# Layer norm, context attention and a gated mixture of experts

A Trainium2 kernel in raw Bass, and a series of changes to it. Each change is traced through the code, then its result is given.

The kernel normalises each sample of `x`, attends to `ctx`, and combines a gate with the outputs of several expert networks. An opening part turns the weights and the context through PSUM and builds the key, value and bias operands. A main loop then runs over `SLOTS = B * NB` first-layer blocks, with the second layer `LAG` slots behind and side steps placed by `plan`. Products run on the tensor engine into eight named PSUM banks, most operands being split into a high and a low float32r part, while the scalar, vector and GpSimd engines evacuate and prepare data. All order between engines comes from explicit semaphores: in the opening the tensor engine counts on `s_prep`, the vector engine on `s_pv` and the scalar engine on `s_pa`, and `take` makes the tensor engine wait for a bank's last reader.

## The inputs

The reference program's inputs, by name, type and shape:

~~~text
x: float32 [8, 512, 256]
cond_1024: float32 [8, 256]
ctx_1024: float32 [8, 64, 256]
L0_xcond_ln_gamma: float32 [256]
L0_xcond_ln_beta: float32 [256]
L0_xcond_Wq: float32 [256, 256]
L0_xcond_Wk: float32 [256, 256]
L0_xcond_Wv: float32 [256, 256]
L0_xcond_router_W: float32 [768, 3]
L0_xcond_router_b: float32 [3]
L0_xcond_e_w1: float32 [3, 768, 512]
L0_xcond_e_b1: float32 [3, 512]
L0_xcond_e_w2: float32 [3, 512, 256]
L0_xcond_e_b2: float32 [3, 256]
L0_xcond_gate_w1: float32 [768, 256]
L0_xcond_gate_b1: float32 [256]
L0_xcond_gate_w2: float32 [256, 256]
L0_xcond_gate_b2: float32 [256]
L0_xcond_out_w: float32 [256, 256]
L0_xcond_out_b: float32 [256]
~~~

## The kernel

This version passes the check below. Parts that the changes do not touch are left out, as marked.

~~~python
from contextlib import ExitStack
import concourse.bass as bass
from concourse import mybir
F32 = mybir.dt.float32
F32R = mybir.dt.float32r
ALU = mybir.AluOpType
ACT = mybir.ActivationFunctionType
AX_X = mybir.AxisListType.X
PART = 128
LN_EPS = 1e-05
SPLIT_PASSES = ((0, 0), (0, 1), (1, 0))
HI, LO = 0, 1
def build(nc, x, cond, ctx, ln_gamma, ln_beta, Wq, Wk, Wv, router_W, router_b,
          e_w1, e_b1, e_w2, e_b2, gate_w1, gate_b1, gate_w2, gate_b2, out_w, out_b, out):
    B, T, H = x.shape
    NP = ctx.shape[1]
    E, _, R = e_w1.shape
    KC = H // PART
    NT = T // PART
    GB = H // PART
    EB = R // PART
    NB = GB + E * EB
    NCOL = NB * PART
    RP = 4
    TURN0 = 1
    NPAIR = B // 2
    assert 2 * NP == PART and B * NP == 512 and T == 512 and KC == 2
    FIRST = [0] + [GB + EB * e for e in range(E)]
    COUNT = [GB] + [EB] * E
    COLS = [slice(f * PART, (f + n) * PART) for f, n in zip(FIRST, COUNT)]
    NG = 1 + E
    GROUP_OF = [g for g in range(NG) for _ in range(COUNT[g])]
    FIRST_NORM = (2, 3)
    NORM_SLOTS = ((8, 13), (7, 9)) + (B - 2) * ((4, 9),)
    QUADS = 4
    QROWS = PART // QUADS
    assert QUADS * KC * QROWS == H
    LAG = 2
    SLOTS = B * NB
    EARLY = 2
    es = ExitStack()
    with es:
        def sb(name, shape, dt=F32):
            return es.enter_context(nc.sbuf_tensor(name, shape, dt))
        def sem(name):
            return es.enter_context(nc.semaphore(name))
        xn = sb("xn", [PART, NT, H])
        NJ = T // QROWS
# ... lines 49 to 54 left out
        VCOL = RP + NCOL
        VCOLS = [slice(RP + c.start if g else 0, RP + c.stop) for g, c in enumerate(COLS)]
# ... lines 57 to 60 left out
        SC = NP + 2 * RP
        qkr = sb("qkr", [PART, 2, KC, B, SC], F32R)
        HRING = 3
# ... lines 64 to 68 left out
        nxf_blocks = nxf[:, :, :].rearrange("p k (j b) -> p k j b", b=QROWS)
        soft = sb("soft", [NP, T])
        soft_blocks = soft[:, :].rearrange("p (j a) -> p j a", a=QROWS)
        logit_blocks = soft_blocks[0:QROWS, :, :]
        wfull = sb("wfull", [NP, T])
        vr = sb("vr", [PART, SC], F32R)
        wT = sb("wT", [PART, 2, T], F32R)
        b2o = sb("b2o", [PART, KC, E])
        gb2_half = sb("gb2_half", [PART, KC])
        p_bc12 = sb("p_bc12", [PART, E - 1, T])
        ident = sb("ident", [PART, PART])
        ones8 = sb("ones8", [8, PART])
        NROWS = NB + 4 * KC + E * KC + B * KC
        rows = hf[0:NROWS, 0, 0:PART]
        RK = 3 * KC
        router_rows = hf[0:RK, 0, PART:PART + E * PART]
        gw2_raw = hf[:, 1, :].rearrange("p (k n) -> p k n", k=GB)
        cols = sb("cols", [PART, NROWS])
        C_B1, C_GAMMA, C_BETA = 0, NB, NB + KC
        C_B2 = C_BETA + KC
        C_COND = C_B2 + E * KC
        C_GB2 = C_COND + B * KC
        C_OUTB = C_GB2 + KC
        zb = sb("zb", [PART, NB, B])
        wr = sb("wr", [PART, 3 * KC, RP])
        rb_bc = sb("rb_bc", [8, E])
        lb = sb("lb", [8, RP])
        lb_diag = sb("lb_diag", [8, B, RP])
        lb_bc = sb("lb_bc", [PART, B, RP])
        stats = sb("stats", [PART, NT, 6])
        mv = sb("mv", [PART, NT, 2])
# ... lines 100 to 111 left out
        xhat_dram = nc.dram_tensor("xhat_dram", [T, H], F32, kind="Internal").ap()
        prob_dram = nc.dram_tensor("prob_dram", [RP, T], F32, kind="Internal").ap()
        raw = ExitStack()
        w1v = raw.enter_context(nc.sbuf_tensor("w1v", [PART, KC, VCOL], F32))
        vT = raw.enter_context(nc.sbuf_tensor("vT", [PART, KC, B * NP], F32))
        STAGES = 3
        stage = raw.enter_context(nc.sbuf_tensor("stage", [PART, STAGES, KC, 512], F32))
        work = raw.enter_context(nc.sbuf_tensor("work", [PART, 5120], F32))
        ctx_raw = work[:, 0:1024].rearrange("p (t h) -> p t h", t=4)
        pT = work[:, 1024:2048].rearrange("p (k n) -> p k n", k=KC)
        wkT = work[:, 2048:2560].rearrange("p (k n) -> p k n", k=KC)
        gT = work[:, 2560:3072].rearrange("p (k n) -> p k n", k=KC)
        wv_raw = work[:, 3072:3584].rearrange("p (k n) -> p k n", k=KC)
        wq_raw = work[:, 3584:4096].rearrange("p (k n) -> p k n", k=KC)
        wk_raw = work[:, 4096:4608].rearrange("p (k n) -> p k n", k=KC)
        wqT = work[:, 4608:5120].rearrange("p (k n) -> p k n", k=KC)
        acc = work[:, 0:1024].rearrange("p (m t) -> p m t", m=KC)
        tg = work[:, 1024:2048].rearrange("p (m t) -> p m t", m=KC)
# ... lines 130 to 140 left out
        HI_STAGE = (None, 2, 0, 1)
        stage_hi = sb("stage_hi", [PART, STAGES, KC, 512], F32R)
        kept = sb("kept", [PART, 3584])
        work_hi = sb("work_hi", [PART, 5120 - 3584], F32R)
        VGATE = VCOLS[0].stop
        w1v_hi = [work_hi[:, 0:KC * VGATE].rearrange("p (k n) -> p k n", k=KC)] \
            + [stage_hi[:, i, :, :] for i in HI_STAGE[1:]]
        vT_hi = work_hi[:, KC * VGATE:KC * VGATE + KC * (B * NP - PART)] \
            .rearrange("p (k n) -> p k n", k=KC)
        VSPLITS = ("w1v1", "w1v3", "w1v2", "w1v0", "vT")
        VSPLIT = {n: i + 1 for i, n in enumerate(VSPLITS)}
        bank = [es.enter_context(nc.psum_tensor(f"bank{i}", [PART, 512], F32)) for i in range(8)]
        PAIR_BANK = (7, 7, 7, 7)
        FIRST_PAIR_BANK = (4, 3, 7, 7)
        B2_BANK = 6
        ZBIAS_BANK = (2, 5, 7, 7)
        ZB, AB, MB = (0, 1, 2), (3, 4, 5), (6, 7)
        LAST_BANK = MB[1]
        s_x = sem("s_x")
        s_x1w, s_x1r = sem("s_x1w"), sem("s_x1r")
        s_xhw, s_xhr, s_turn, s_xq = (sem(n) for n in ("s_xhw", "s_xhr", "s_turn", "s_xq"))
        s_pw, s_pbc, s_phc = sem("s_pw"), sem("s_pbc"), sem("s_phc")
        s_rows, s_eb2, s_ctx, s_wk, s_wq, s_wv = (sem(n) for n in ("s_rows", "s_eb2", "s_ctx", "s_wk", "s_wq", "s_wv"))
        s_wr, s_ow, s_owq, s_gw2 = (sem(n) for n in ("s_wr", "s_ow", "s_owq", "s_gw2"))
        s_w1v = [sem(f"s_w1v{c}") for c in range(NG)]
# ... lines 166 to 168 left out
        s_pool0 = sem("s_pool0")
        s_prep = sem("s_prep")
        s_warm = sem("s_warm")
        s_pv = sem("s_pv")
        s_pa = sem("s_pa")
        s_w1hi, s_w1lo = sem("s_w1hi"), sem("s_w1lo")
        s_gwhi, s_gwlo = sem("s_gwhi"), sem("s_gwlo")
# ... lines 176 to 201 left out
        def stage_of(kind, g):
            u = staged.index((kind, g))
            transfers = sum(1 if k == "c" else QUADS for k, _ in staged[u % STAGES:u + 1:STAGES])
            return u % STAGES, (s_stage[u % STAGES], 16 * transfers)
        FIRST_PLAN = {0: ["b2o", "ewT0"], 2: ["b2+", "rm_+"], 3: ["fold0", "shi2"], 4: ["px_", "zb2+", "slo2+", "ewT1+", "pr_"], 6: ["fold1", "split3", "ewT2"], 7: ["xt", "vwp3"], 8: ["fold2", "nx", "vsplit1"], 9: ["sc+", "zb3", "vsplit3"], 10: ["vsplit2"], 11: ["ex+", "wg"], 12: ["vr+", "whi+"], 13: ["wlo+"]}
        SECOND_PLAN = {0: ["lg_+"], 1: ["px_+"], 2: ["pr_", "vsplit0"], 3: ["vsplit4"], 4: ["nx"], 6: ["vwp0", "sc+"], 7: ["vwp1+"], 8: ["ex", "wg"], 9: ["vwp2+"], 10: ["vr", "wlo"], 11: ["whi", "vwp3"], 12: ["lg+"], 13: ["pr"]}
        THIRD_PLAN = {0: ["px_"], 2: ["nx"], 5: ["sc"], 7: ["wg"], 8: ["ex"], 9: ["wlo"], 10: ["whi", "vr"], 11: ["lg"],
                      12: ["pr"], 13: ["px"]}
        EVEN_PLAN = {2: ["nx"], 5: ["sc"], 7: ["wg"], 8: ["ex"], 9: ["wlo"], 10: ["whi", "vr"], 11: ["lg"], 12: ["pr"],
                     13: ["px"]}
        ODD_PLAN = {2: ["nx"], 3: ["vwp0"], 4: ["vwp1+"], 5: ["sc"], 7: ["vwp2", "wg"], 8: ["ex"], 9: ["wlo"],
                    10: ["whi", "vr"], 11: ["lg", "vwp3"], 12: ["pr"], 13: ["px"]}
        PLANS = (FIRST_PLAN, SECOND_PLAN, THIRD_PLAN)
        PE_STEPS = ("sc", "lg", "vwp", "b2", "fold", "zb")
        def plan(engine, b, j, when):
# ... lines 217 to 219 left out
            for now in at.get(j, ()) if nxt < B else ():
# ... lines 221 to 254 left out
                else:
                    early, late = ("post", "post") if inner and engine == "act" else \
                        ("mid", "mid") if inner else ("pre", "post")
                    steps += [(f, *args) for f in pre.get(engine, []) if when == early]
                    steps += [(f, *args) for f in post.get(engine, []) if when == late]
            if when == "post" and engine == "act" and j == GB + LAG - 1:
# ... lines 261 to 268 left out
                norm_slots = NORM_SLOTS[b]
                if b + 2 < B and j in norm_slots:
                    steps.append(("stats" if j == norm_slots[0] else "normalise", b + 2))
                if 1 <= b < B - 2 and j == NB - 1:
                    steps.append(("x_turn", b + 2))
                if b == 1 and j == 2:
                    steps.append(("x_turn", 2))
            return steps
        def run_plan(steps, engine, b, j, when):
            for name, *args in plan(engine, b, j, when):
                steps[name](*args)
        PREP = {n: i + 1 for i, n in enumerate(
            ("wkT", "wqT", "pT0", "pT1", "gT", "qk0", "cols", "qk1", "vT0", "vT1", "lb", "lb_bc"))}
        PV = {n: i + 1 for i, n in enumerate(("wkT", "pT0", "cols", "qk0", "qk1", "lb", "lb_bc"))}
        PA = {n: i + 1 for i, n in enumerate(("wqT", "pT1", "gT", "qk0", "qk1", "vT0", "vT1"))}
        def x_written(b):
            return (s_x1w, 16) if b == TURN0 else (s_xhw, 16 * (b - TURN0))
        def x_turned(b):
            return (s_x1r, 16 * QUADS) if b == TURN0 else (s_xhr, 16 * QUADS * (b - TURN0))
        def quad_rows(v):
            if len(v.shape) == 2:
                return v.rearrange("(q k a) n -> k q a n", k=KC, a=QROWS)
            return v.rearrange("(q k a) -> k q a", k=KC, a=QROWS)
        def quad_cols(m):
            return m.rearrange("p (q k a) -> p k q a", k=KC, a=QROWS)
        small = {"gate_b1": (C_B1, gate_b1.rearrange("(r c) -> r c", c=PART)),
                 "e_b1": (C_B1 + GB, e_b1.rearrange("e (i c) -> (e i) c", c=PART)),
                 "gamma": (C_GAMMA, quad_rows(ln_gamma)),
                 "beta": (C_BETA, quad_rows(ln_beta)),
# ... lines 298 to 300 left out
        ROW_LOADS = len(small) + 2
        def load_router(eng):
            eng.dma_start(router_rows[0:KC, :].rearrange("k (q c) -> k q c", q=QUADS),
                          router_W[0:H, :].rearrange("(q k a) e -> k q (a e)", k=KC, a=QROWS)).then_inc(s_rows, 16)
            eng.dma_start(router_rows[KC:RK, :], router_W[H:3 * H, :].rearrange("(k p) e -> k (p e)", p=PART))\
                .then_inc(s_rows, 16)
        def load_expert_bias(eng):
            src = e_b2.rearrange("e (q k a) -> k e q a", k=KC, a=QROWS)
            for k in range(KC):
                dst = rows[C_B2 + k * E:C_B2 + (k + 1) * E, :].rearrange("e (q a) -> e q a", a=QROWS)
                eng.dma_start(dst, src[k]).then_inc(s_eb2, 16)
        def load_rows(eng, name):
            first, src = small[name]
            dst = rows[first:first + src.shape[0], :]
            if len(src.shape) == 3:
                dst = dst.rearrange("k (q a) -> k q a", a=QROWS)
            eng.dma_start(dst, src).then_inc(s_rows, 16)
        def quad_view(tokens, q):
            cols = slice(q * (H // QUADS), (q + 1) * (H // QUADS))
            return tokens.rearrange("(j b) h -> b j h", b=QROWS)[:, :, cols]
        def half_tokens(m):
            return slice(m * NJ // KC, (m + 1) * NJ // KC)
        def quad_of(tile, q):
            return tile[q * QROWS:(q + 1) * QROWS, :, :]
# ... lines 325 to 340 left out
        def _(sp):
# ... lines 342 to 348 left out
            def load_xq(b):
                if b >= 1:
                    sp.wait_ge(s_out, 16 * QUADS * b)
                for q in range(QUADS):
                    sp.dma_start(quad_of(xq, q), quad_view(x[b], q)).then_inc(s_xq, 16)
            def store_p(b):
                sp.wait_ge(s_ph, b + 1)
                if b >= 1:
                    sp.wait_ge(s_pbc, 32 * b)
                sp.dma_start(prob_dram.rearrange("e (j b) -> (e j) b", b=QROWS).rearrange("(g c) b -> c g b", c=QROWS),
                             phT[:, :].rearrange("c (g b) -> c g b", b=QROWS)).then_inc(s_pw, 16)
# ... lines 360 to 368 left out
            def first_layer(g, part):
                w = gate_w1 if g == 0 else e_w1[g - 1]
                return w[part * H:(part + 1) * H, :]
            def square(w):
                return w.rearrange("(k p) n -> p k n", p=PART)
            def load_w1v(g):
                sp.dma_start(w1v[:, :, RP + COLS[g].start:RP + COLS[g].stop], square(first_layer(g, 1))).then_inc(s_w1v[g], 16)
# ... lines 376 to 407 left out
            sp.dma_start(wk_raw, Wk.rearrange("(p k) n -> p k n", p=PART)).then_inc(s_wk, 16)
            sp.dma_start(wq_raw, Wq.rearrange("(p k) n -> p k n", p=PART)).then_inc(s_wq, 16)
            load_x(0)
            sp.dma_start(wv_raw, square(Wv)).then_inc(s_wv, 16)
# ... lines 412 to 435 left out
            def store(b):
                sp.wait_ge(s_o, KC * (b + 1))
                for q in range(QUADS):
                    sp.dma_start(quad_view(out[b], q), quad_of(xq, q)).then_inc(s_out, 16)
            def store_half(b, m):
                sp.wait_ge(s_o, KC * b + m + 1)
                for q in range(QUADS // 2):
                    sp.dma_start(quad_view(out[b], q)[:, half_tokens(m), :],
                                 quad_of(xq, q)[:, half_tokens(m), :]).then_inc(s_out, 16)
# ... lines 445 to 473 left out
        def h_tile(s, part):
            return nx[:, (B - 2) % 2, part, 0, :] if s == SLOTS - 1 else h[:, s % HRING, part, :]
        @blk.tensor
        def _(pe):
            readers = {}
            def take(i, last_reader=None):
                if i in readers:
                    pe.wait_ge(*readers[i])
                readers[i] = last_reader
                return bank[i]
            def split_product(dst, pairs, first=True, last=True):
# ... lines 485 to 490 left out
                return mm
            def x_transpose(b):
                pe.wait_ge(s_xhat, b + 1)
                for k in range(KC):
                    dst = take(MB[k], (s_nf, KC * b + k + 1))
                    for t in range(NT):
                        mm = pe.transpose(dst[:, t:NT * PART:NT], xhat0[:, t, k * PART:(k + 1) * PART], ident[:, :])
                mm.then_inc(s_xT, 1)
# ... lines 499 to 510 left out
            def logits(b):
                pe.wait_ge(s_wT, b + 1)
                pe.wait_ge(s_vr, b + 1)
                pe.matmul(bank[MB[0]][0:SC, :], vr[:, :], wT[:, b % 2, :], start=False, stop=True,
                          skip_group_check=True).then_inc(s_lg, 1)
# ... lines 516 to 548 left out
            def anchor_product(g):
                i, arrived = stage_of("c", g)
                pe.wait_ge(*arrived)
                dst = take(ZBIAS_BANK[g], (s_zb, g + 1))
                for c in range(COUNT[g]):
                    for k in range(KC):
                        mm = pe.matmul(dst[:, c * B:(c + 1) * B], stage[:, i, k, c * PART:(c + 1) * PART],
                                       cols[:, C_COND + k:C_COND + B * KC:KC], start=k == 0, stop=k == KC - 1)
                mm.then_inc(s_zbc, 1)
            def b2_product():
                pe.wait_ge(s_owq, KC)
                pe.wait_ge(s_pv, PV["cols"])
                dst = take(B2_BANK, (s_b2o, 1))
                for m in range(KC):
                    for k in range(KC):
                        mm = pe.matmul(dst[:, m * E:(m + 1) * E], ow_raw[:, k, m * PART:(m + 1) * PART],
                                       cols[:, C_B2 + k * E:C_B2 + (k + 1) * E], start=k == 0, stop=k == KC - 1)
                mm.then_inc(s_b2p, 1)
            steps = {"sc": scores, "lg": logits, "vwp": pair_product,
                     "b2": b2_product, "fold": w2_fold, "zb": anchor_product}
            done = 0
            def prep(name, mm):
                nonlocal done
                done += 1
                assert PREP[name] == done
                mm.then_inc(s_prep, 1)
            def product(name, i, reader, lhs, rhs, n=B * NP, m=PART):
                dst = take(i, reader)
                for k in range(KC):
                    mm = pe.matmul(dst[0:m, 0:n], lhs(k), rhs(k), start=k == 0, stop=k == KC - 1)
                prep(name, mm)
            def turn(name, i, reader, raw):
                dst = take(i, reader)
                for j in range(KC):
                    for k in range(KC):
                        mm = pe.transpose(dst[:, j * H + k:(j + 1) * H:KC], raw[:, k, j * PART:(j + 1) * PART], ident[:, :])
                prep(name, mm)
            def keep_busy(n):
                for _ in range(n):
                    pe.matmul(bank[7][:, 0:2 * PART], warm[:, 0:PART], warm, start=True, stop=True)
            pe.wait_ge(s_warm, 1)
            keep_busy(12)
            pe.wait_ge(s_pool0, 2)
            pe.wait_ge(s_wk, 16)
            turn("wkT", 0, (s_pv, PV["wkT"]), wk_raw)
            pe.wait_ge(s_wq, 16)
            turn("wqT", 1, (s_pa, PA["wqT"]), wq_raw)
            keep_busy(3)
            pe.wait_ge(s_ctx, 16)
            for k in range(KC):
                dst = take(2 + k, (s_pv, PV["pT0"]) if k == 0 else (s_pa, PA["pT1"]))
                for t in range(4):
                    mm = pe.transpose(dst[:, t:4 * PART:4], ctx_raw[:, t, k * PART:(k + 1) * PART], ident[:, :])
                prep(f"pT{k}", mm)
            pe.wait_ge(s_pv, PV["wkT"])
            pe.wait_ge(s_pa, PA["wqT"])
            dst = take(4, (s_pa, PA["gT"]))
            for j in range(KC):
                for k in range(KC):
                    mm = pe.matmul(dst[:, j * H:(j + 1) * H], wkT[:, k, j * PART:(j + 1) * PART], wqT[:, k, :],
                                   start=k == 0, stop=k == KC - 1)
            prep("gT", mm)
            keep_busy(3)
            def keys(i):
                product(f"qk{i}", i, (s_pv, PV[f"qk{i}"]),
                        lambda j: gT[:, j, i * PART:(i + 1) * PART], lambda j: pT[:, j, :])
            def values(j):
                product(f"vT{j}", 2 + j, (s_pa, PA[f"vT{j}"]), lambda k: wv_raw[:, k, j * PART:(j + 1) * PART],
                        lambda k: pT[:, k, :])
            pe.wait_ge(s_pa, PA["gT"])
            pe.wait_ge(s_pv, PV["pT0"])
            pe.wait_ge(s_pa, PA["pT1"])
            keys(0)
            pe.wait_ge(s_rows, 16 * ROW_LOADS)
            pe.wait_ge(s_eb2, 16 * KC)
            dst = take(5, (s_pv, PV["cols"]))
            pe.transpose(dst[:, 0:NROWS], rows, ident[0:NROWS, 0:NROWS])
            for e in range(E):
                mm = pe.transpose(dst[:, NROWS + e * RK:NROWS + (e + 1) * RK], router_rows[:, e:E * PART:E],
                                  ident[0:RK, 0:RK])
            prep("cols", mm)
            keys(1)
            pe.wait_ge(s_wv, 16)
            values(0)
            x_transpose(0)
            values(1)
            pe.wait_ge(s_pv, PV["qk1"])
            pe.wait_ge(s_pool0, 7)
            scores(0)
            pe.wait_ge(s_pv, PV["cols"])
            product("lb", 5, (s_pv, PV["lb"]), lambda k: cols[:, C_COND + k:C_COND + B * KC:KC],
                    lambda k: wr[:, 2 * KC + k, :], n=RP, m=B)
            anchor_product(0)
            pe.wait_ge(s_pa, PA["vT1"])
            pair_product(0, 0)
            pair_product(0, 1)
            pe.wait_ge(s_pv, PV["lb"])
            prep("lb_bc", pe.matmul(take(5, (s_pv, PV["lb_bc"]))[:, 0:B * RP], ones8[:, :],
                                    lb_diag[:, :, :].rearrange("p b c -> p (b c)"), start=True, stop=True))
            def first_layer_nx(s):
# ... lines 649 to 656 left out
                if s == SLOTS - 1:
                    pe.wait_ge(s_h, 2 * (s - 2))
                dst = (bank[ZB[s % 3]] if s >= 3 else take(ZB[s % 3]))[:, :]
                block = slice(j * PART, (j + 1) * PART)
                split_product(dst, [(lambda part, k=k: w1n[:, part, k, block],
                                     lambda part, k=k: nx[:, b % 2, part, k, :]) for k in range(KC)], last=False)
            def first_layer_evidence(s):
                b, j = divmod(s, NB)
# ... lines 665 to 734 left out
                if LAG <= s < SLOTS - EB + LAG:
                    second_layer(s - LAG)
            last_group()
        def h_free(eng, s):
            b, j = divmod(s, NB)
            g = GROUP_OF[j]
            if j == FIRST[g] + COUNT[g] - 1:
                eng.wait_ge(s_acc, 2 * (NG * b + g + 1))
            else:
                eng.wait_ge(s_w2, s + 1 - (NG * b + g))
        @blk.scalar
        def _(act):
            act.dma_start(ctx_raw, ctx.rearrange("b q h -> (b q) h").rearrange("(p t) h -> p t h", p=PART))\
               .then_inc(s_ctx, 16)
            for name in small:
                load_rows(act, name)
            def nx_hi(b):
                for k in range(KC):
                    act.wait_ge(s_nf, KC * b + k + 1)
                    if b >= 2 and k == 0:
                        act.wait_ge(s_z, NB * (b - 1))
                    act.copy(nx[:, b % 2, HI, k, :], nxf[:, k, :]).then_inc(s_nhi, 1)
            def exp(b):
                act.wait_ge(s_d, b + 1)
                act.activation(soft[:, :], soft[:, :], ACT.Exp, scale=H ** -0.5).then_inc(s_e, 1)
            def w_hi(b):
                act.wait_ge(s_wc, b + 1)
                if b >= 2:
                    act.wait_ge(s_z, NB * (b - 1))
                act.copy(wT[0:NP, b % 2, :], wfull[:, :]).then_inc(s_whi, 1)
            def vr_copy(b):
                act.wait_ge(s_dup[0], 32 * (b + 1))
                if b >= 1:
                    act.wait_ge(s_lg, b)
                act.copy(vr[:, NP:SC].rearrange("p (a c) -> p a c", a=2), vw[:, :, 0:RP]).then_inc(s_vr, 1)
            def exp_router(b):
                act.wait_ge(s_d3, b + 1)
                act.activation(lge[:, :, :], lg[:, :, 0:E], ACT.Exp).then_inc(s_e3, 1)
            def pair_hi(pair, g):
                act.wait_ge(s_vwp, NG * pair + g + 1)
                if pair >= 1:
                    act.wait_ge(s_dup[g], 32 * 2 * pair)
                src = bank[(PAIR_BANK if pair else FIRST_PAIR_BANK)[g]]
                act.copy(vw_pair[:, HI, VCOLS[g]], src[:, 0:VCOLS[g].stop - VCOLS[g].start]).then_inc(s_phi, 1)
            def fold_hi(e):
                for i in range(2):
                    act.wait_ge(s_fold, 2 * e + i + 1)
                    act.copy(w2[:, HI, e * EB + 2 * i:e * EB + 2 * i + 2, :].rearrange("p i h -> p (i h)"),
                             bank[MB[i]][:, :]).then_inc(s_fhi, 1)
            def gate_tanh(b):
                if b == 0:
# ... lines 786 to 788 left out
                for m in range(KC):
                    u = 2 * NG * b + m
                    act.wait_ge(s_acc, u + 1)
                    act.activation(tg[:, m, :], bank[AB[u % 3]][:, :], ACT.Tanh, scale=0.5,
                                   bias=gb2_half[:, m:m + 1]).then_inc(s_tg, 1)
            def gate_factor(b):
                for m in range(KC):
                    act.wait_ge(s_tg, KC * b + m + 1)
                    act.activation(tg[:, m, :], tg[:, m, :], ACT.Copy, bias=1.0).then_inc(s_gate, 1)
            def w1_hi(g):
                i, arrived = stage_of("n", g)
                act.wait_ge(*arrived)
                act.copy(w1n[:, HI, :, COLS[g]], stage[:, i, :, 0:COUNT[g] * PART]).then_inc(s_w1hi, 1)
            def v_hi(n):
                if n == NG:
                    act.copy(vT_hi, vT[:, :, PART:]).then_inc(s_vhi, 1)
                    return
                if n == 0:
                    act.wait_ge(s_fold, 2 * E)
                else:
                    act.wait_ge(*{("n", 3): (s_w1lo, NG), ("c", 3): (s_zbc, NG), ("w2", 2): (s_ewT, E)}[
                        [p for i, p in enumerate(staged) if i % STAGES == HI_STAGE[n]][-1]])
                act.copy(w1v_hi[n], w1v[:, :, VCOLS[n]]).then_inc(s_vhi, 1)
            steps = {"v_hi": v_hi, "nx_hi": nx_hi, "exp": exp, "w_hi": w_hi, "vr_copy": vr_copy, "exp_router": exp_router,
                     "pair_hi": pair_hi, "fold_hi": fold_hi, "gate_tanh": gate_tanh, "gate_factor": gate_factor,
                     "w1_hi": w1_hi}
            def prep(name, dst, i):
                act.wait_ge(s_prep, PREP[name])
                act.copy(dst, bank[i][:, :]).then_inc(s_pa, 1)
            def keys_hi(i):
                act.wait_ge(s_prep, PREP[f"qk{i}"])
                act.copy(qkr[:, HI, i, :, 0:NP], bank[i][:, :].rearrange("p (b n) -> p b n", b=B)).then_inc(s_pa, 1)
            prep("wqT", wqT.rearrange("p k n -> p (k n)"), 1)
            load_router(act)
            prep("pT1", pT[:, 1, :], 3)
            act.wait_ge(s_prep, PREP["gT"])
            for j in range(KC):
                ins = act.copy(gT[:, j, :].rearrange("p (k q a) -> p k q a", k=KC, a=QROWS),
                               quad_cols(bank[4][:, j * H:(j + 1) * H]))
            ins.then_inc(s_pa, 1)
            keys_hi(0)
            keys_hi(1)
            nx_hi(0)
            prep("vT0", vT[:, 0, :], 2)
            w1_hi(0)
            prep("vT1", vT[:, 1, :], 3)
            pair_hi(0, 0)
            exp(0)
            pair_hi(0, 1)
            w1_hi(1)
            act.wait_ge(s_gw2, 16)
            for k in range(GB):
                act.copy(gw2[:, HI, k, :].rearrange("p (m q a) -> p m q a", m=KC, a=QROWS), quad_cols(gw2_raw[:, k, :]))\
                   .then_inc(s_gwhi, 1)
            w_hi(0)
            vr_copy(0)
            pair_hi(0, 2)
            for s in range(SLOTS):
                b, j = divmod(s, NB)
                run_plan(steps, "act", b, j, "pre")
                if b == 0 and j == FIRST[GROUP_OF[j]]:
                    act.wait_ge(s_zb, GROUP_OF[j] + 1)
                if s == 1:
                    act.wait_ge(s_gwlo, GB)
                act.wait_ge(s_z, s + 1)
                if s >= 2:
                    act.wait_ge(s_hlo, s - 1)
                z = bank[ZB[s % 3]][:, :]
                act.activation(hf[:, s % 2, :], z, ACT.Silu, bias=zb[:, j, b:b + 1]).then_inc(s_h, 1)
                if HRING <= s < SLOTS - 1:
                    h_free(act, s - HRING)
                act.activation(h_tile(s, HI), z, ACT.Silu, bias=zb[:, j, b:b + 1]).then_inc(s_h, 1)
                run_plan(steps, "act", b, j, "post")
            for m in range(KC):
# ... lines 863 to 867 left out
        def _(dve):
            chain = 0
            def link(ins):
                nonlocal chain
                chain += 1
                ins.then_inc(s_vc, 1)
                dve.wait_ge(s_vc, chain)
            def stats_of(b):
                dve.wait_ge(s_x, 16 * (b + 1))
                for t in range(NT):
                    ins = dve.bn_stats(stats[:, t, :], xn[:, t, :])
                link(ins)
                for t in range(NT):
                    ins = dve.bn_aggr(mv[:, t, :], stats[:, t, :])
                link(ins)
                if b >= 1:
                    dve.wait_ge(s_rstd, b)
                dve.tensor_scalar(ve[:, :], mv[:, :, 1], LN_EPS, None, ALU.add).then_inc(s_ve, 1)
            def normalise(b):
                dve.wait_ge(s_rstd, b + 1)
                if b == 1:
                    dve.wait_ge(s_xT, 1)
                for t in range(NT):
                    src, dst = xn[:, t, :], xn[:, t, :]
                    if b < TURN0:
                        src = quad_cols(src)
                        dst = xhat0[:, t, :].rearrange("p (k q a) -> p k q a", k=KC, a=QROWS)
                    ins = dve.tensor_scalar(dst, src, mv[:, t, 0:1], rstd[:, t:t + 1], ALU.subtract, ALU.mult)
                ins.then_inc(s_xhat, 1)
            def affine(b, k, src):
                dve.tensor_scalar(nxf[:, k, :], src, cols[:, C_GAMMA + k:C_GAMMA + k + 1],
                                  cols[:, C_BETA + k:C_BETA + k + 1], ALU.mult, ALU.add).then_inc(s_nf, 1)
            def nx_full(b):
                dve.wait_ge(s_xT, b + 1)
                if b >= 1:
                    dve.wait_ge(s_nhi, KC * b)
                    dve.wait_ge(s_nlo, KC * b)
                for k in range(KC):
                    affine(b, k, bank[MB[k]][:, :])
# ... lines 907 to 914 left out
            def y_turn(b):
                dve.wait_ge(s_y, KC * (b + 1))
                dve.transpose(quad_blocks, acc_blocks).then_inc(s_yq, 1)
            def nx_lo(b):
                if b >= 2:
                    dve.wait_ge(s_z, NB * (b - 1))
                for k in range(KC):
                    dve.wait_ge(s_nhi, KC * b + k + 1)
                    dve.tensor_tensor(nx[:, b % 2, LO, k, :], nxf[:, k, :],
                                      nx[:, b % 2, HI, k, :].bitcast(F32), ALU.subtract).then_inc(s_nlo, 1)
            def over_last(v, n):
                return v.unsqueeze(2).broadcast_to([v.shape[0], NJ, n])
            def both_halves(kind, op):
                link(dve.tensor_copy(upper_red[:, kind, :], part_red[QROWS:NP, kind, :]))
                link(dve.tensor_tensor(whole_red[0:QROWS, kind, :], part_red[0:QROWS, kind, :], upper_red[:, kind, :], op))
            def score_max(b):
                dve.wait_ge(s_sc, b + 1)
                link(dve.transpose(soft[:, :], bank[MB[0]][0:NP, :]))
                link(dve.tensor_reduce(part_red[:, 0, :], soft_blocks, AX_X, ALU.max))
                both_halves(0, ALU.max)
                link(dve.tensor_copy(whole_red[QROWS:NP, 0, :], whole_red[0:QROWS, 0, :]))
                dve.tensor_tensor(soft_blocks, soft_blocks, over_last(whole_red[:, 0, :], QROWS),
                                  ALU.subtract).then_inc(s_d, 1)
# ... lines 938 to 945 left out
            def w_lo(b):
                if b >= 2:
                    dve.wait_ge(s_z, NB * (b - 1))
                dve.wait_ge(s_whi, b + 1)
                dve.tensor_tensor(wT[NP:PART, b % 2, :], wfull[:, :], wT[0:NP, b % 2, :].bitcast(F32),
                                  ALU.subtract).then_inc(s_wT, 1)
            def logit_turn(b):
                dve.wait_ge(s_lg, b + 1)
                dve.transpose(soft[0:QROWS, :], bank[MB[0]][NP:NP + QROWS, :]).then_inc(s_lgq, 1)
            def router_max(b):
                dve.wait_ge(s_lgq, b + 1)
# ... lines 957 to 974 left out
            def pair_lo(pair, g):
                dve.wait_ge(s_phi, NG * pair + g + 1)
                src = bank[(PAIR_BANK if pair else FIRST_PAIR_BANK)[g]]
                dve.tensor_tensor(vw_pair[:, LO, VCOLS[g]], src[:, 0:VCOLS[g].stop - VCOLS[g].start],
                                  vw_pair[:, HI, VCOLS[g]].bitcast(F32), ALU.subtract).then_inc(s_plo, 1)
# ... lines 980 to 993 left out
            def w1_lo(g):
                i, _ = stage_of("n", g)
                dve.wait_ge(s_w1hi, g + 1)
                dve.tensor_tensor(w1n[:, LO, :, COLS[g]], stage[:, i, :, 0:COUNT[g] * PART],
                                  w1n[:, HI, :, COLS[g]].bitcast(F32), ALU.subtract).then_inc(s_w1lo, 1)
# ... lines 999 to 1025 left out
            done = 0
            def prep(name, ins):
                nonlocal done
                done += 1
                assert PV[name] == done
                ins.then_inc(s_pv, 1)
            def prep_copy(name, dst, i, n=512):
                dve.wait_ge(s_prep, PREP[name])
                prep(name, dve.tensor_copy(dst, bank[i][:, 0:n]))
            def keys_lo(i):
                dve.wait_ge(s_pa, PA[f"qk{i}"])
                src = bank[i][:, :].rearrange("p (b n) -> p b n", b=B)
                prep(f"qk{i}", dve.tensor_tensor(qkr[:, LO, i, :, 0:NP], src, qkr[:, HI, i, :, 0:NP].bitcast(F32),
                                                 ALU.subtract))
            def gate_lo():
                for k in range(GB):
                    dve.wait_ge(s_gwhi, k + 1)
                    hi, lo = (gw2[:, part, k, :].rearrange("p (m q a) -> p m q a", m=KC, a=QROWS) for part in (HI, LO))
                    dve.tensor_tensor(lo, quad_cols(gw2_raw[:, k, :]), hi.bitcast(F32), ALU.subtract)                       .then_inc(s_gwlo, 1)
            dve.memset(warm.bitcast(F32), 0.0).then_inc(s_warm, 1)
            dve.memset(ones8[:, :], 1.0)
            dve.memset(ph[:, :], 0.0)
            dve.memset(vr[:, :].bitcast(F32), 0.0)
            link(dve.memset(lb[:, :], 0.0))
            prep_copy("wkT", wkT.rearrange("p k n -> p (k n)"), 0)
            prep_copy("pT0", pT[:, 0, :], 2)
            stats_of(0)
            dve.wait_ge(s_prep, PREP["cols"])
            dve.wait_ge(s_pool0, 3)
            dve.tensor_copy(cols[:, :], bank[5][:, 0:NROWS])
            prep("cols", dve.tensor_copy(wr[:, :, 0:E],
                                         bank[5][:, NROWS:NROWS + E * RK].rearrange("p (e k) -> p k e", k=RK)))
            normalise(0)
            keys_lo(0)
            keys_lo(1)
            dve.wait_ge(s_pv, PV["cols"])
            nx_full(0)
            nx_lo(0)
            w1_lo(0)
            score_max(0)
            dve.wait_ge(s_wr, 16)
            dve.wait_ge(s_prep, PREP["lb"])
            link(dve.tensor_tensor(lb[:, 0:E], bank[5][0:8, 0:E], rb_bc[:, :], ALU.add))
            dve.wait_ge(s_pool0, 2)
            prep("lb", dve.tensor_tensor(lb_diag[:, :, :], ident[0:8, 0:B].unsqueeze(2).broadcast_to([8, B, RP]),
                                         lb[:, :].unsqueeze(1).broadcast_to([8, B, RP]), ALU.mult))
            pair_lo(0, 0)
            z_bias(0)
            prep_copy("lb_bc", lb_bc[:, :, :].rearrange("p b c -> p (b c)"), 5, B * RP)
            weights(0)
            pair_lo(0, 1)
# ... lines 1077 to 1082 left out
            def expert(b, g, m, dst, weight):
                u = 2 * (NG * b + g) + m
                dve.wait_ge(s_acc, u + 1)
                dve.scalar_tensor_tensor(dst[:, m, :], bank[AB[u % 3]][:, :], b2o[:, m, g - 1:g], weight,
                                         ALU.add, ALU.mult).then_inc(s_comb, 1)
            def first_expert(b, m):
                if b == 0:
                    dve.wait_ge(s_b2o, 1)
                dve.wait_ge(s_pbc, 32 * (b + 1))
                expert(b, 1, m, acc, p_bc[0])
            def second_expert(b, m):
                if b == B - 1:
                    dve.wait_ge(s_tgq, m + 1)
                expert(b, 2, m, tmp, tg[:, m, :] if b == B - 1 else p_bc[1])
            def third_expert(b, m):
                dve.wait_ge(s_tgp, KC * b + m + 1)
                dve.wait_ge(s_pair, KC * b + m + 1)
                expert(b, E, m, tmp, tgp[m])
            def add_base(b):
                for m in range(KC):
                    dve.wait_ge(s_base, KC * b + m + 1)
                    dve.wait_ge(s_comb, 2 * (E * b + E - 1) + m + 1)
                    dve.tensor_tensor(acc[:, m, :], acc[:, m, :], tmp[:, m, :], ALU.add).then_inc(s_y, 1)
            def last_turn(src):
                link(dve.transpose(quad_blocks, src))
            def first_done():
                dve.wait_ge(s_base, KC * B)
                dve.wait_ge(s_o, KC * (B - 1))
                last_turn(acc_blocks)
            def second_done():
                dve.wait_ge(s_comb, 2 * (E * (B - 1) + 2))
                last_turn(tmp_blocks)
            def add_turned(m=None):
                dve.wait_ge(s_xq, 16 * QUADS * B)
                tokens = slice(0, NJ) if m is None else half_tokens(m)
                link(dve.tensor_tensor(xq[:, tokens, :], xq[:, tokens, :], quad[:, tokens, :], ALU.add))
            def last_expert():
                b = B - 1
                u = 2 * (NG * b + E)
                for i, (m, js) in enumerate(((0, slice(0, NJ)), (1, half_tokens(0)), (1, half_tokens(1)))):
# ... lines 1123 to 1133 left out
                    else:
                        ins.then_inc(s_o, 1)
            for s in range(SLOTS + LAG):
                b, j = divmod(s, NB)
# ... lines 1138 to 1173 left out
        def _(pool):
            def reciprocal_std(b):
                pool.wait_ge(s_ve, b + 1)
                if b >= 1:
                    pool.wait_ge(s_xhat, b)
                pool.tensor_tensor(rstd[:, :], ve[:, :], minus_half[:, :], ALU.pow).then_inc(s_rstd, 1)
# ... lines 1180 to 1213 left out
            reciprocal_std(0)
            pool.wait_ge(s_pv, PV["cols"])
            pool.tensor_copy(w1v[:, :, 0:RP], wr[:, KC:2 * KC, :]).then_inc(s_pool0, 1)
            wr_nx = wr[:, 0:KC, :].unsqueeze(2).broadcast_to([PART, KC, B, RP])
# ... lines 1218 to 1222 left out
            pool.tensor_tensor(qkr[:, LO, :, :, router], wr_nx, qkr[:, HI, :, :, router].bitcast(F32),
                               ALU.subtract).then_inc(s_pool0, 1)
            pool.wait_ge(s_pv, PV["qk1"])
            pool.dma_start(gw2_raw, gate_w2.rearrange("(k p) n -> p k n", p=PART)).then_inc(s_gw2, 16)
            pool.wait_ge(s_prep, PREP["vT1"])
            for k in range(KC):
                pool.dma_start(ow_in[:, k, :], quad_rows(out_w)[k]).then_inc(s_ow, 16)
            pool.wait_ge(s_ow, 16 * KC)
            pool.wait_ge(s_prep, PREP["wqT"])
            for k in range(KC):
                pool.tensor_copy(ow_raw[:, k, :].rearrange("p (m q a) -> p m q a", m=KC, a=QROWS),
                                 quad_cols(ow_in[:, k, :])).then_inc(s_owq, 1)
            reciprocal_std(1)
            turn_x(pool, 1)
# ... lines 1237 to 1251 left out
_INS = ["x", "cond_1024", "ctx_1024", "L0_xcond_ln_gamma", "L0_xcond_ln_beta", "L0_xcond_Wq", "L0_xcond_Wk",
# ... lines 1253 to 1255 left out
def kernel(**inputs):
# ... lines 1257 to 1262 left out
    for name in _INS:
        a = _np.ascontiguousarray(inputs[name])
        arrays[f"in_{name}_dram"] = a
        args.append(nc.dram_tensor(f"in_{name}_dram", a.shape, _mybir.dt.from_np(a.dtype), kind="ExternalInput").ap())
    shape = tuple(inputs["x"].shape)
    args.append(nc.dram_tensor("out_0_dram", shape, _mybir.dt.float32, kind="ExternalOutput").ap())
# ... lines 1269 to 1272 left out
~~~

## The check

Each version is built for the chip and then run in the instruction-level simulator with its race detector on. The run must end, and the outputs must be finite and agree with the reference within bounds. A version can fail by a data race (a PSUM bank conflict among them), a semaphore race, a deadlock, NaN or inf, wrong values, a read of memory that it has not written, or a refusal by the build. The simulator fills memory that was never written with NaN and refuses most reads of bytes that still belong to an earlier tile.

## Change 1, to the kernel above

~~~diff
--- before.py
+++ after.py
@@ -278,9 +278,9 @@
             for name, *args in plan(engine, b, j, when):
                 steps[name](*args)
         PREP = {n: i + 1 for i, n in enumerate(
-            ("wkT", "wqT", "pT0", "pT1", "gT", "qk0", "cols", "qk1", "vT0", "vT1", "lb", "lb_bc"))}
+            ("wkT", "wqT", "pT0", "pT1", "gT0", "gT1", "cols", "qk0", "qk1", "vT0", "vT1", "lb", "lb_bc"))}
         PV = {n: i + 1 for i, n in enumerate(("wkT", "pT0", "cols", "qk0", "qk1", "lb", "lb_bc"))}
-        PA = {n: i + 1 for i, n in enumerate(("wqT", "pT1", "gT", "qk0", "qk1", "vT0", "vT1"))}
+        PA = {n: i + 1 for i, n in enumerate(("wqT", "pT1", "gT0", "gT1", "qk0", "qk1", "vT0", "vT1"))}
         def x_written(b):
             return (s_x1w, 16) if b == TURN0 else (s_xhw, 16 * (b - TURN0))
         def x_turned(b):
@@ -587,13 +587,13 @@
                 for _ in range(n):
                     pe.matmul(bank[7][:, 0:2 * PART], warm[:, 0:PART], warm, start=True, stop=True)
             pe.wait_ge(s_warm, 1)
-            keep_busy(12)
+            keep_busy(11)
             pe.wait_ge(s_pool0, 2)
             pe.wait_ge(s_wk, 16)
             turn("wkT", 0, (s_pv, PV["wkT"]), wk_raw)
             pe.wait_ge(s_wq, 16)
             turn("wqT", 1, (s_pa, PA["wqT"]), wq_raw)
-            keep_busy(3)
+            keep_busy(2)
             pe.wait_ge(s_ctx, 16)
             for k in range(KC):
                 dst = take(2 + k, (s_pv, PV["pT0"]) if k == 0 else (s_pa, PA["pT1"]))
@@ -602,23 +602,18 @@
                 prep(f"pT{k}", mm)
             pe.wait_ge(s_pv, PV["wkT"])
             pe.wait_ge(s_pa, PA["wqT"])
-            dst = take(4, (s_pa, PA["gT"]))
+            dst = take(4, (s_pa, PA["gT1"]))
             for j in range(KC):
                 for k in range(KC):
                     mm = pe.matmul(dst[:, j * H:(j + 1) * H], wkT[:, k, j * PART:(j + 1) * PART], wqT[:, k, :],
                                    start=k == 0, stop=k == KC - 1)
-            prep("gT", mm)
-            keep_busy(3)
+                prep(f"gT{j}", mm)
             def keys(i):
                 product(f"qk{i}", i, (s_pv, PV[f"qk{i}"]),
                         lambda j: gT[:, j, i * PART:(i + 1) * PART], lambda j: pT[:, j, :])
             def values(j):
                 product(f"vT{j}", 2 + j, (s_pa, PA[f"vT{j}"]), lambda k: wv_raw[:, k, j * PART:(j + 1) * PART],
                         lambda k: pT[:, k, :])
-            pe.wait_ge(s_pa, PA["gT"])
-            pe.wait_ge(s_pv, PV["pT0"])
-            pe.wait_ge(s_pa, PA["pT1"])
-            keys(0)
             pe.wait_ge(s_rows, 16 * ROW_LOADS)
             pe.wait_ge(s_eb2, 16 * KC)
             dst = take(5, (s_pv, PV["cols"]))
@@ -627,10 +622,13 @@
                 mm = pe.transpose(dst[:, NROWS + e * RK:NROWS + (e + 1) * RK], router_rows[:, e:E * PART:E],
                                   ident[0:RK, 0:RK])
             prep("cols", mm)
+            pe.wait_ge(s_pv, PV["pT0"])
+            pe.wait_ge(s_pa, PA["gT1"])
+            keys(0)
             keys(1)
+            x_transpose(0)
             pe.wait_ge(s_wv, 16)
             values(0)
-            x_transpose(0)
             values(1)
             pe.wait_ge(s_pv, PV["qk1"])
             pe.wait_ge(s_pool0, 7)
@@ -744,10 +742,15 @@
                 eng.wait_ge(s_w2, s + 1 - (NG * b + g))
         @blk.scalar
         def _(act):
+            early = ("gate_b1", "e_b1")
+            for name in early:
+                load_rows(act, name)
             act.dma_start(ctx_raw, ctx.rearrange("b q h -> (b q) h").rearrange("(p t) h -> p t h", p=PART))\
                .then_inc(s_ctx, 16)
+            load_router(act)
             for name in small:
-                load_rows(act, name)
+                if name not in early:
+                    load_rows(act, name)
             def nx_hi(b):
                 for k in range(KC):
                     act.wait_ge(s_nf, KC * b + k + 1)
@@ -819,13 +822,11 @@
                 act.wait_ge(s_prep, PREP[f"qk{i}"])
                 act.copy(qkr[:, HI, i, :, 0:NP], bank[i][:, :].rearrange("p (b n) -> p b n", b=B)).then_inc(s_pa, 1)
             prep("wqT", wqT.rearrange("p k n -> p (k n)"), 1)
-            load_router(act)
             prep("pT1", pT[:, 1, :], 3)
-            act.wait_ge(s_prep, PREP["gT"])
             for j in range(KC):
-                ins = act.copy(gT[:, j, :].rearrange("p (k q a) -> p k q a", k=KC, a=QROWS),
-                               quad_cols(bank[4][:, j * H:(j + 1) * H]))
-            ins.then_inc(s_pa, 1)
+                act.wait_ge(s_prep, PREP[f"gT{j}"])
+                act.copy(gT[:, j, :].rearrange("p (k q a) -> p k q a", k=KC, a=QROWS),
+                         quad_cols(bank[4][:, j * H:(j + 1) * H])).then_inc(s_pa, 1)
             keys_hi(0)
             keys_hi(1)
             nx_hi(0)
@@ -1056,10 +1057,10 @@
             prep("cols", dve.tensor_copy(wr[:, :, 0:E],
                                          bank[5][:, NROWS:NROWS + E * RK].rearrange("p (e k) -> p k e", k=RK)))
             normalise(0)
+            dve.wait_ge(s_pv, PV["cols"])
+            nx_full(0)
             keys_lo(0)
             keys_lo(1)
-            dve.wait_ge(s_pv, PV["cols"])
-            nx_full(0)
             nx_lo(0)
             w1_lo(0)
             score_max(0)
~~~

The change splits the `gT` product into separately announced halves `gT0` and `gT1` in bank 4, reorders the opening work on three engines, issues the router load earlier and trims `keep_busy`. Two things are to be checked: whether the tensor engine's write of the second half and the scalar engine's read of the first never meet in `bank[4]`, and whether the reordered waits on `s_prep`, `s_pv` and `s_pa` can all be met.

`dst = take(4, (s_pa, PA["gT1"]))` runs once, before the loop over `j`. For `j` = 0 the tensor engine writes columns 0 to 255 of bank 4, and `prep(f"gT{j}", mm)` raises `s_prep` to 5. It goes straight on to columns 256 to 511 of the same bank, with no `pe.wait_ge` between the halves. The scalar engine passes `act.wait_ge(s_prep, PREP[f"gT{j}"])` at 5 and reads columns 0 to 255 on all 128 partitions, while the `gT1` matmuls are covered only by count 6.

Disjoint columns do not separate the two. The Trainium skill's page "PSUM — Partial Sum Buffer" states that two engines on one bank and quadrant at once collide, whichever bytes they touch. The first copy therefore races with the second half's writes.

The waits can be met: each engine's steps follow `PREP`, `PV` and `PA`. `nx_full(0)` needs `s_xT`, which `x_transpose(0)` raises before the tensor engine waits for `PV["qk1"]`. The unordered use of `bank[4]` breaks the version.

Verdict: it fails with a data race.

Result: the version failed with a data race.

~~~text
PsumBankConflict: PSUM bank conflict (core 0): Activation READ(bank4) and the earlier PE WRITE(bank4) both use PSUM bank 4, partitions 0-31, and nothing orders them: the earlier instruction is PE instruction #33 and engine Activation is only synchronized with PE instructions through #31. Two engines may not access one 2048-byte PSUM bank within the same 32-partition quadrant at the same time, reads included and whether or not their bytes overlap (here partitions 0-127 on PE and 0-127 on Activation): the bank is one single-ported RAM per partition and the hardware does not arbitrate. On trn2 the NEFF runs to completion and NRT reports TRAINIUM_NC_ERROR_TYPE_PSUM_COLLISION (NRT_EXEC_COMPLETED_WITH_ERR, code 1004), a colliding read can return corrupted data and a colliding Activation or DVE write is mostly dropped; measured for every pairing of a PE write, an Activation read or write and a DVE read or write in one block, clean across quadrants and across banks. Order the two with a semaphore wait, or put them on different banks. (neuron-cc's scheduler fences such pairs, in a pass concourse does not run; Tile serializes the accesses to each PSUM bank.)
[cut]
~~~

## Change 2, to the kernel above

~~~diff
--- before.py
+++ after.py
@@ -150,6 +150,7 @@
         VSPLITS = ("w1v1", "w1v3", "w1v2", "w1v0", "vT")
         VSPLIT = {n: i + 1 for i, n in enumerate(VSPLITS)}
         bank = [es.enter_context(nc.psum_tensor(f"bank{i}", [PART, 512], F32)) for i in range(8)]
+        GT_BANK = (4, 6)
         PAIR_BANK = (7, 7, 7, 7)
         FIRST_PAIR_BANK = (4, 3, 7, 7)
         B2_BANK = 6
@@ -278,9 +279,9 @@
             for name, *args in plan(engine, b, j, when):
                 steps[name](*args)
         PREP = {n: i + 1 for i, n in enumerate(
-            ("wkT", "wqT", "pT0", "pT1", "gT", "qk0", "cols", "qk1", "vT0", "vT1", "lb", "lb_bc"))}
+            ("wkT", "wqT", "pT0", "pT1", "gT0", "gT1", "cols", "qk0", "qk1", "vT0", "vT1", "lb", "lb_bc"))}
         PV = {n: i + 1 for i, n in enumerate(("wkT", "pT0", "cols", "qk0", "qk1", "lb", "lb_bc"))}
-        PA = {n: i + 1 for i, n in enumerate(("wqT", "pT1", "gT", "qk0", "qk1", "vT0", "vT1"))}
+        PA = {n: i + 1 for i, n in enumerate(("wqT", "pT1", "gT0", "gT1", "qk0", "qk1", "vT0", "vT1"))}
         def x_written(b):
             return (s_x1w, 16) if b == TURN0 else (s_xhw, 16 * (b - TURN0))
         def x_turned(b):
@@ -593,7 +594,7 @@
             turn("wkT", 0, (s_pv, PV["wkT"]), wk_raw)
             pe.wait_ge(s_wq, 16)
             turn("wqT", 1, (s_pa, PA["wqT"]), wq_raw)
-            keep_busy(3)
+            keep_busy(2)
             pe.wait_ge(s_ctx, 16)
             for k in range(KC):
                 dst = take(2 + k, (s_pv, PV["pT0"]) if k == 0 else (s_pa, PA["pT1"]))
@@ -602,23 +603,18 @@
                 prep(f"pT{k}", mm)
             pe.wait_ge(s_pv, PV["wkT"])
             pe.wait_ge(s_pa, PA["wqT"])
-            dst = take(4, (s_pa, PA["gT"]))
             for j in range(KC):
+                dst = take(GT_BANK[j], (s_pa, PA[f"gT{j}"]))
                 for k in range(KC):
-                    mm = pe.matmul(dst[:, j * H:(j + 1) * H], wkT[:, k, j * PART:(j + 1) * PART], wqT[:, k, :],
+                    mm = pe.matmul(dst[:, 0:H], wkT[:, k, j * PART:(j + 1) * PART], wqT[:, k, :],
                                    start=k == 0, stop=k == KC - 1)
-            prep("gT", mm)
-            keep_busy(3)
+                prep(f"gT{j}", mm)
             def keys(i):
                 product(f"qk{i}", i, (s_pv, PV[f"qk{i}"]),
                         lambda j: gT[:, j, i * PART:(i + 1) * PART], lambda j: pT[:, j, :])
             def values(j):
                 product(f"vT{j}", 2 + j, (s_pa, PA[f"vT{j}"]), lambda k: wv_raw[:, k, j * PART:(j + 1) * PART],
                         lambda k: pT[:, k, :])
-            pe.wait_ge(s_pa, PA["gT"])
-            pe.wait_ge(s_pv, PV["pT0"])
-            pe.wait_ge(s_pa, PA["pT1"])
-            keys(0)
             pe.wait_ge(s_rows, 16 * ROW_LOADS)
             pe.wait_ge(s_eb2, 16 * KC)
             dst = take(5, (s_pv, PV["cols"]))
@@ -627,10 +623,13 @@
                 mm = pe.transpose(dst[:, NROWS + e * RK:NROWS + (e + 1) * RK], router_rows[:, e:E * PART:E],
                                   ident[0:RK, 0:RK])
             prep("cols", mm)
+            pe.wait_ge(s_pv, PV["pT0"])
+            pe.wait_ge(s_pa, PA["gT1"])
+            keys(0)
             keys(1)
+            x_transpose(0)
             pe.wait_ge(s_wv, 16)
             values(0)
-            x_transpose(0)
             values(1)
             pe.wait_ge(s_pv, PV["qk1"])
             pe.wait_ge(s_pool0, 7)
@@ -744,10 +743,15 @@
                 eng.wait_ge(s_w2, s + 1 - (NG * b + g))
         @blk.scalar
         def _(act):
+            early = ("gate_b1", "e_b1")
+            for name in early:
+                load_rows(act, name)
             act.dma_start(ctx_raw, ctx.rearrange("b q h -> (b q) h").rearrange("(p t) h -> p t h", p=PART))\
                .then_inc(s_ctx, 16)
+            load_router(act)
             for name in small:
-                load_rows(act, name)
+                if name not in early:
+                    load_rows(act, name)
             def nx_hi(b):
                 for k in range(KC):
                     act.wait_ge(s_nf, KC * b + k + 1)
@@ -819,13 +823,11 @@
                 act.wait_ge(s_prep, PREP[f"qk{i}"])
                 act.copy(qkr[:, HI, i, :, 0:NP], bank[i][:, :].rearrange("p (b n) -> p b n", b=B)).then_inc(s_pa, 1)
             prep("wqT", wqT.rearrange("p k n -> p (k n)"), 1)
-            load_router(act)
             prep("pT1", pT[:, 1, :], 3)
-            act.wait_ge(s_prep, PREP["gT"])
             for j in range(KC):
-                ins = act.copy(gT[:, j, :].rearrange("p (k q a) -> p k q a", k=KC, a=QROWS),
-                               quad_cols(bank[4][:, j * H:(j + 1) * H]))
-            ins.then_inc(s_pa, 1)
+                act.wait_ge(s_prep, PREP[f"gT{j}"])
+                act.copy(gT[:, j, :].rearrange("p (k q a) -> p k q a", k=KC, a=QROWS),
+                         quad_cols(bank[GT_BANK[j]][:, 0:H])).then_inc(s_pa, 1)
             keys_hi(0)
             keys_hi(1)
             nx_hi(0)
@@ -1056,10 +1058,10 @@
             prep("cols", dve.tensor_copy(wr[:, :, 0:E],
                                          bank[5][:, NROWS:NROWS + E * RK].rearrange("p (e k) -> p k e", k=RK)))
             normalise(0)
+            dve.wait_ge(s_pv, PV["cols"])
+            nx_full(0)
             keys_lo(0)
             keys_lo(1)
-            dve.wait_ge(s_pv, PV["cols"])
-            nx_full(0)
             nx_lo(0)
             w1_lo(0)
             score_max(0)
~~~

The change computes the two halves of `gT` in separate banks named by `GT_BANK`, announces each on its own, reorders the opening work on three engines and shortens one `keep_busy`. Two things are to be checked: whether the new order of steps matches `PREP`, `PV` and `PA` with every wait reachable, and whether bank 6 is free of the `gT1` read before `x_transpose(0)` writes it.

The tensor engine calls `prep` for `wkT`, `wqT`, `pT0`, `pT1`, `gT0`, `gT1`, `cols`, `qk0`, `qk1`, `vT0`, `vT1`, `lb`, `lb_bc`, counts 1 to 13 as in `PREP`. Before `keys(0)` it needs `s_pv` at 2 and `s_pa` at 4, and those steps wait for `s_prep` no higher than 6. `load_router(act)` now precedes the scalar engine's first wait, and each name of `small` is loaded once, so `s_rows` fills. On the vector engine `normalise(0)` raises `s_xhat`, `x_transpose(0)` answers with `s_xT`, and `nx_full(0)` proceeds. The tensor engine asks for `PV["qk1"]` only after `values(1)`, so no circle forms.

For `j` = 1, `take(GT_BANK[j], (s_pa, PA[f"gT{j}"]))` records `s_pa` at 4 as the reader of bank 6. The scalar copy of that half raises `s_pa` to 4 on completion. The next `take` of bank 6 is in `x_transpose(0)`, through `MB[0]`, and waits for that count. The first copy reads bank 4 while the second product fills bank 6, a different bank.

Verdict: it passes the check.

Result: the version passed the check.

## Change 3, on top of change 2

~~~diff
--- before.py
+++ after.py
@@ -78,6 +78,7 @@
         p_bc12 = sb("p_bc12", [PART, E - 1, T])
         ident = sb("ident", [PART, PART])
         ones8 = sb("ones8", [8, PART])
+        silu_of_one = sb("silu_of_one", [8, 1])
         NROWS = NB + 4 * KC + E * KC + B * KC
         rows = hf[0:NROWS, 0, 0:PART]
         RK = 3 * KC
@@ -280,8 +281,8 @@
                 steps[name](*args)
         PREP = {n: i + 1 for i, n in enumerate(
             ("wkT", "wqT", "pT0", "pT1", "gT0", "gT1", "cols", "qk0", "qk1", "vT0", "vT1", "lb", "lb_bc"))}
-        PV = {n: i + 1 for i, n in enumerate(("wkT", "pT0", "cols", "qk0", "qk1", "lb", "lb_bc"))}
-        PA = {n: i + 1 for i, n in enumerate(("wqT", "pT1", "gT0", "gT1", "qk0", "qk1", "vT0", "vT1"))}
+        PV = {n: i + 1 for i, n in enumerate(("wkT", "wqT", "cols", "qk0", "qk1", "lb", "lb_bc"))}
+        PA = {n: i + 1 for i, n in enumerate(("pT0", "pT1", "gT0", "gT1", "qk0", "qk1", "vT0", "vT1"))}
         def x_written(b):
             return (s_x1w, 16) if b == TURN0 else (s_xhw, 16 * (b - TURN0))
         def x_turned(b):
@@ -588,21 +589,20 @@
                 for _ in range(n):
                     pe.matmul(bank[7][:, 0:2 * PART], warm[:, 0:PART], warm, start=True, stop=True)
             pe.wait_ge(s_warm, 1)
-            keep_busy(12)
+            keep_busy(11)
             pe.wait_ge(s_pool0, 2)
             pe.wait_ge(s_wk, 16)
             turn("wkT", 0, (s_pv, PV["wkT"]), wk_raw)
             pe.wait_ge(s_wq, 16)
-            turn("wqT", 1, (s_pa, PA["wqT"]), wq_raw)
+            turn("wqT", 1, (s_pv, PV["wqT"]), wq_raw)
             keep_busy(2)
             pe.wait_ge(s_ctx, 16)
             for k in range(KC):
-                dst = take(2 + k, (s_pv, PV["pT0"]) if k == 0 else (s_pa, PA["pT1"]))
+                dst = take(2 + k, (s_pa, PA[f"pT{k}"]))
                 for t in range(4):
                     mm = pe.transpose(dst[:, t:4 * PART:4], ctx_raw[:, t, k * PART:(k + 1) * PART], ident[:, :])
                 prep(f"pT{k}", mm)
-            pe.wait_ge(s_pv, PV["wkT"])
-            pe.wait_ge(s_pa, PA["wqT"])
+            pe.wait_ge(s_pv, PV["wqT"])
             for j in range(KC):
                 dst = take(GT_BANK[j], (s_pa, PA[f"gT{j}"]))
                 for k in range(KC):
@@ -610,8 +610,11 @@
                                    start=k == 0, stop=k == KC - 1)
                 prep(f"gT{j}", mm)
             def keys(i):
-                product(f"qk{i}", i, (s_pv, PV[f"qk{i}"]),
-                        lambda j: gT[:, j, i * PART:(i + 1) * PART], lambda j: pT[:, j, :])
+                dst = take(i, (s_pv, PV[f"qk{i}"]))
+                for j in range(KC):
+                    pe.wait_ge(s_pa, PA[f"gT{j}"])
+                    mm = pe.matmul(dst[:, :], gT[:, j, i * PART:(i + 1) * PART], pT[:, j, :], start=j == 0, stop=j == KC - 1)
+                prep(f"qk{i}", mm)
             def values(j):
                 product(f"vT{j}", 2 + j, (s_pa, PA[f"vT{j}"]), lambda k: wv_raw[:, k, j * PART:(j + 1) * PART],
                         lambda k: pT[:, k, :])
@@ -623,8 +626,6 @@
                 mm = pe.transpose(dst[:, NROWS + e * RK:NROWS + (e + 1) * RK], router_rows[:, e:E * PART:E],
                                   ident[0:RK, 0:RK])
             prep("cols", mm)
-            pe.wait_ge(s_pv, PV["pT0"])
-            pe.wait_ge(s_pa, PA["gT1"])
             keys(0)
             keys(1)
             x_transpose(0)
@@ -822,7 +823,7 @@
             def keys_hi(i):
                 act.wait_ge(s_prep, PREP[f"qk{i}"])
                 act.copy(qkr[:, HI, i, :, 0:NP], bank[i][:, :].rearrange("p (b n) -> p b n", b=B)).then_inc(s_pa, 1)
-            prep("wqT", wqT.rearrange("p k n -> p (k n)"), 1)
+            prep("pT0", pT[:, 0, :], 2)
             prep("pT1", pT[:, 1, :], 3)
             for j in range(KC):
                 act.wait_ge(s_prep, PREP[f"gT{j}"])
@@ -844,6 +845,7 @@
                    .then_inc(s_gwhi, 1)
             w_hi(0)
             vr_copy(0)
+            act.activation(silu_of_one[:, :], ones8[:, 0:1], ACT.Silu)
             pair_hi(0, 2)
             for s in range(SLOTS):
                 b, j = divmod(s, NB)
@@ -1050,7 +1052,7 @@
             dve.memset(vr[:, :].bitcast(F32), 0.0)
             link(dve.memset(lb[:, :], 0.0))
             prep_copy("wkT", wkT.rearrange("p k n -> p (k n)"), 0)
-            prep_copy("pT0", pT[:, 0, :], 2)
+            prep_copy("wqT", wqT.rearrange("p k n -> p (k n)"), 1)
             stats_of(0)
             dve.wait_ge(s_prep, PREP["cols"])
             dve.wait_ge(s_pool0, 3)
~~~

The change swaps the engines that copy `wqT` and `pT0`, moves the `gT` waits inside `keys`, drops one `keep_busy` matmul and adds a Silu activation into `silu_of_one`. Two things are to be checked: whether the renumbered `PV` and `PA` waits cover every read of `wkT`, `wqT`, `pT` and `gT`, and whether the write of `ones8` is ordered before the scalar engine reads it.

The vector engine now copies `wkT` and `wqT`, raising `s_pv` to 1 and 2; its third step, `cols`, needs `s_prep` at 7. `pe.wait_ge(s_pv, PV["wqT"])` asks for 2, so both operands of the `gT` matmuls are complete. The scalar engine raises `s_pa` for `pT0`, `pT1`, `gT0`, `gT1`, 1 to 4. In `keys` the matmul for `j` = 0 waits for 3 and the one for `j` = 1 for 4, so each finds its part of `gT` and `pT` written. `values` follows `keys`, so 4 covers its reads of `pT`.

`dve.memset(ones8[:, :], 1.0)` stands before `link(dve.memset(lb[:, :], 0.0))`, where the vector engine waits for the later memset. Before the Silu, the scalar engine passes `act.wait_ge(s_nf, KC * b + k + 1)` in `nx_hi(0)`, raised by `affine` much later on the vector queue. The Trainium skill's page "PSUM — Partial Sum Buffer" calls that queue strict FIFO, so `ones8` is written. The Silu carries no increment and moves no count.

Verdict: it passes the check.

Result: the version passed the check.

## Change 4, on top of change 2

This one passes the check and is taken as given; later changes start from it.

~~~diff
--- before.py
+++ after.py
@@ -588,13 +588,13 @@
                 for _ in range(n):
                     pe.matmul(bank[7][:, 0:2 * PART], warm[:, 0:PART], warm, start=True, stop=True)
             pe.wait_ge(s_warm, 1)
-            keep_busy(12)
+            keep_busy(11)
             pe.wait_ge(s_pool0, 2)
             pe.wait_ge(s_wk, 16)
             turn("wkT", 0, (s_pv, PV["wkT"]), wk_raw)
             pe.wait_ge(s_wq, 16)
             turn("wqT", 1, (s_pa, PA["wqT"]), wq_raw)
-            keep_busy(2)
+            keep_busy(3)
             pe.wait_ge(s_ctx, 16)
             for k in range(KC):
                 dst = take(2 + k, (s_pv, PV["pT0"]) if k == 0 else (s_pa, PA["pT1"]))
~~~

## Change 5, on top of change 4

~~~diff
--- before.py
+++ after.py
@@ -594,7 +594,7 @@
             turn("wkT", 0, (s_pv, PV["wkT"]), wk_raw)
             pe.wait_ge(s_wq, 16)
             turn("wqT", 1, (s_pa, PA["wqT"]), wq_raw)
-            keep_busy(3)
+            keep_busy(2)
             pe.wait_ge(s_ctx, 16)
             for k in range(KC):
                 dst = take(2 + k, (s_pv, PV["pT0"]) if k == 0 else (s_pa, PA["pT1"]))
@@ -827,7 +827,7 @@
             for j in range(KC):
                 act.wait_ge(s_prep, PREP[f"gT{j}"])
                 act.copy(gT[:, j, :].rearrange("p (k q a) -> p k q a", k=KC, a=QROWS),
-                         quad_cols(bank[GT_BANK[j]][:, 0:H])).then_inc(s_pa, 1)
+                         quad_cols(bank[4][:, j * H:(j + 1) * H])).then_inc(s_pa, 1)
             keys_hi(0)
             keys_hi(1)
             nx_hi(0)
~~~

The change shortens the `keep_busy` after the `wqT` turn by one matmul and makes the scalar engine's `gT` copy read `bank[4][:, j * H:(j + 1) * H]`. Two things are to be checked: whether the bank and columns read for each `j` hold the product that `PREP[f"gT{j}"]` announces, and whether the `ctx_raw` transposes are ordered by `s_ctx` whatever the length of `keep_busy`.

`GT_BANK` is `(4, 6)`, and the matmuls write `dst[:, 0:H]` with `H` = 256. For `j` = 0 the product lands in columns 0 to 255 of bank 4, announced by `s_prep` at 5; for `j` = 1 it lands in columns 0 to 255 of bank 6, announced by 6. The scalar copy now reads `bank[4][:, j * H:(j + 1) * H]`. Its first pass matches the product. Its second pass, let through at 6, reads columns 256 to 511 of bank 4.

Nothing has filled those columns. The earlier tensor work goes to banks 7, 0, 1, 2 and 3, and `cols` goes to bank 5. Before `keys(0)` the tensor engine waits for `PA["gT1"]`, the count this very copy raises, so no later product can come first. The read meets PSUM that the kernel has not yet written; a chip would return whatever the bank held as half of `gT`.

The `ctx_raw` transposes follow `pe.wait_ge(s_ctx, 16)` whatever `keep_busy` does, so that place is sound. The second copy alone fails.

Verdict: it reads memory that it has not written, or goes out of bounds.

Result: the version read memory that it had not written, or went out of bounds.

~~~text
RuntimeError: Attempt to read data for psum tensor bank4 (id: 5) accessed memory that's uninitialized
~~~
